# A change to a kernel

A Trainium2 kernel in Tile for eight cores. Each change is traced through the code before it is run; then its result is given, and at the end why.

## The inputs

From the reference program:

~~~python
kernel_name = 'mk_conv_preact_d1_conv_nchw384_r2_1af4f1'
_drawn_inputs = setup_float32
def setup_float32(seed: int=0):
    np.random.seed(seed)
    _w = jnp.asarray
    def _rec_inputs():
        import jax
        import jax.numpy as jnp
        _gk = jax.random.key(0)
        x = -0.0003483 + 1 * jax.random.normal(jax.random.fold_in(_gk, 1), (16, 192, 48, 48), jnp.float32)
        return x
    x = _rec_inputs()
    def _L0_conv_setup():
        import jax, jax.numpy as jnp
        import numpy as np
        EPS = 1e-12
        key = jax.random.key(0)
        k1, k2, k3 = jax.random.split(key, 3)
        b, c, H, W = (16, 192, 48, 48)
        heads = 8
        x = jax.random.normal(k1, (b, c, H, W), dtype=jnp.float32)
        w_qkv = jax.random.normal(k2, (c, 3 * c), dtype=jnp.float32) / np.sqrt(c)
        temperature = jnp.ones((1, heads, 1, 1), dtype=jnp.float32)
        w_out = jax.random.normal(k3, (c, c), dtype=jnp.float32) / np.sqrt(c)
        b_out = jnp.zeros((c,), dtype=jnp.float32)
        return {'x': x, 'w_qkv': w_qkv, 'temperature': temperature, 'w_out': w_out, 'b_out': b_out}
    _L0_conv_all = _L0_conv_setup()
    _L0_conv_in = {k: v for k, v in _L0_conv_all.items() if k in ('w_qkv', 'temperature', 'w_out', 'b_out')}
    del _L0_conv_all
    return {'x': x, 'L0_conv_w_qkv': _L0_conv_in['w_qkv'], 'L0_conv_temperature': _L0_conv_in['temperature'], 'L0_conv_w_out': _L0_conv_in['w_out'], 'L0_conv_b_out': _L0_conv_in['b_out']}
def setup_float32(seed=0):
    import zlib
    import numpy as np
    out = dict(_drawn_inputs(seed))
    spreads = {'L0_conv_temperature': (1.0, 0.2), 'L0_conv_b_out': (0.0, 0.1)}
    factors = {}
    for name, (base, spread) in spreads.items():
        noise = np.random.default_rng([zlib.crc32(name.encode()), seed]).standard_normal(out[name].shape)
        drawn = base * np.exp(spread * noise) if base else spread * noise
        out[name] = jnp.asarray(drawn.astype(out[name].dtype))
    for name, factor in factors.items():
        out[name] = (out[name] * factor).astype(out[name].dtype)
    return out
def setup_inputs():
    return {k: jnp.asarray(v).astype(jnp.bfloat16) for k, v in setup_float32(0).items()}
~~~

## The kernel

This version passes the check below.

~~~python
import numpy as np
import ml_dtypes
from concourse import mybir
from concourse import bass
from concourse.masks import make_identity
from concourse.libnrt import (
    PhysicalAddress,
    get_dma_mask_from_physical,
    logical_to_physical_core_id,
)
BF = mybir.dt.bfloat16
F32 = mybir.dt.float32
ALU = mybir.AluOpType
ACTF = mybir.ActivationFunctionType
ENG = mybir.EngineType
AX = mybir.AxisListType
PSUM = bass.MemoryType.PSUM
NB = 2
N = 2304
CH = 96
NBLK = N // 128
CUTS = ((0, 384, 896, 1408, 1856, N), (0, 768, 1536, 1920, N))
GROUPS = ((1,), (4, 5), (2, 3), (6, 7))
LSC = 2.0**24
BIG = 2.0**46
ROWK = float(np.sqrt(1.0 / (72.0 * N)))
def input_shard_spec():
    return {"x": (("core_a", "core_b", "hbm"), None, None, None)}
def _senders(arm):
    base = arm.logical - arm.logical % 8
    dst = logical_to_physical_core_id(base, arm.node_id_4)
    masks = {}
    for r in range(1, 8):
        src = logical_to_physical_core_id(base + r, arm.node_id_4)
        masks[r] = get_dma_mask_from_physical(src, dst)
    pa = PhysicalAddress.from_phys(dst, node_id=arm.node_id_4)
    return masks, dict(pid=pa.pnc, routing_id=pa.rid)
def _constants(nc):
    ident = np.eye(CH, dtype=np.float32)
    grp = np.arange(CH) // 6
    same = (grp[:, None] == grp[None, :]).astype(np.float32)
    f32 = np.concatenate([ident, same / (6.0 * N)], axis=1)
    hsel = (np.arange(CH)[None, :] // 24 == np.arange(4)[:, None]).astype(np.float32)
    b16 = np.zeros((CH, 5 * CH), np.float32)
    b16[:, 0:CH] = same
    b16[:, CH : 2 * CH] = same - 12.0 * ident
    b16[0, 2 * CH : 3 * CH] = 1.0
    b16[1:5, 2 * CH : 3 * CH] = hsel
    for t in range(2):
        b16[0, (3 + t) * CH : (4 + t) * CH] = -BIG
        b16[1:5, (3 + t) * CH : (4 + t) * CH] = BIG * hsel
    bf = lambda a: np.ascontiguousarray(a).astype(ml_dtypes.bfloat16)
    return (
        nc.inline_tensor(np.ascontiguousarray(f32), name="tab_f32"),
        nc.inline_tensor(bf(b16), name="tab_b16"),
    )
def kernel(tc, ins, outs):
    nc = tc.nc
    x, wqkv, temp = ins["x"], ins["L0_conv_w_qkv"], ins["L0_conv_temperature"]
    wout, bout = ins["L0_conv_w_out"], ins["L0_conv_b_out"]
    xv = x.rearrange("b (t p) h w -> b p t (h w)", t=2)
    ov = outs[0].rearrange("(r b) (t p) h w -> b p r t (h w)", b=NB, t=2)
    tab_f, tab_b = _constants(nc)
    with (
        tc.sbuf_pool(name="cst", bufs=1) as cst,
        tc.sbuf_pool(name="big", bufs=1) as big,
        tc.sbuf_pool(name="wk", bufs=2) as wk,
        tc.tile_pool(name="ps", bufs=2, space=PSUM) as ps,
    ):
        recv = []
        for b in range(NB):
            for p in range(len(CUTS[b]) - 1):
                w = CUTS[b][p + 1] - CUTS[b][p]
                recv.append([big.tile([CH, len(g), 2, w], BF, name=f"recv{b}_{p}_{g[0]}") for g in GROUPS])
        flat = [t for row in recv for t in row]
        identb = cst.tile([CH, CH], BF, name="identb")
        make_identity(nc, identb[:])
        xs = [big.tile([CH, 2, N], BF, name=f"x{b}") for b in range(NB)]
        for k, (a, e) in enumerate(
            ((0, 256), (256, 768), (768, 1280), (1280, 1792), (1792, N))
        ):
            (nc.scalar if k in (1, 3) else nc.sync).dma_start(
                out=xs[0][:, :, a:e], in_=xv[0, :, :, a:e]
            )
        nc.scalar.preload_act_table_set("natural_log_exp_and_others")
        tf = cst.tile([CH, 2 * CH], F32, name="tf")
        nc.sync.dma_start(out=tf[:], in_=tab_f[:])
        tb = cst.tile([CH, 5 * CH], BF, name="tb")
        nc.sync.dma_start(out=tb[:], in_=tab_b[:])
        wsb = cst.tile([CH, 2, 576], BF, name="wsb")
        nc.sync.dma_start(out=wsb[:], in_=wqkv.rearrange("(t p) j -> p t j", t=2))
        tmp = cst.tile([CH, 8], BF, name="tmp")
        bo = cst.tile([1, 192], BF, name="bo")
        with nc.allow_non_contiguous_dma(reason="eight values on every partition"):
            nc.scalar.dma_start(
                out=tmp[:], in_=temp.rearrange("a h c d -> a (h c d)").to_broadcast([CH, 8])
            )
        nc.scalar.dma_start(out=bo[:], in_=bout.rearrange("(a j) -> a j", a=1))
        wo = cst.tile([CH, 2, 192], BF, name="wo")
        nc.sync.dma_start(out=wo[:], in_=wout.rearrange("(t p) j -> p t j", t=2))
        for a, e in ((0, N // 2), (N // 2, N)):
            nc.sync.dma_start(out=xs[1][:, :, a:e], in_=xv[1, :, :, a:e])
        pid = nc.sync.partition_id()
        identf = tf[:, 0:CH]
        bd = tf[:, CH : 2 * CH]
        rowc = tb[:, 0 : 2 * CH].rearrange("p (k c) -> p k c", k=2)
        warm = cst.tile([128, 256], BF, name="warm")
        nc.vector.memset(warm[:], 0.0)
        xts = []
        for b in range(NB):
            xt = big.tile([128, NBLK, 193], BF, name=f"xt{b}")
            nc.vector.memset(xt[:, :, 192:193], 1.0)
            xts.append(xt)
        ones = cst.tile([CH, CH], BF, name="ones")
        nc.gpsimd.memset(ones[:], 1.0)
        epsc = cst.tile([CH, 3], F32, name="epsc")
        nc.gpsimd.memset(epsc[:, 0:1], 1e-5)
        nc.gpsimd.memset(epsc[:, 1:2], float(np.log(2.0) * 12))
        nc.gpsimd.memset(epsc[:, 2:3], 2.0**-63)
        res = [
            [
                big.tile([CH, 2, CUTS[b][p + 1] - CUTS[b][p]], BF, name=f"res{b}_{p}")
                for p in range(len(CUTS[b]) - 1)
            ]
            for b in range(NB)
        ]
        wvt = cst.tile([CH, 2, 192], BF, name="wvt")
        wkt = cst.tile([CH, 2, 192], BF, name="wkt")
        for i in range(2):
            nc.gpsimd.tensor_tensor(
                wkt[:, i].rearrange("p (h d) -> p h d", h=8),
                wsb[:, i, 192:384].rearrange("p (h d) -> p h d", h=8),
                tmp[:].rearrange("p (h a) -> p h a", a=1).to_broadcast([CH, 8, 24]),
                ALU.mult,
            )
        ga, gb = [None, None], [None, None]
        class Unit:
            def __init__(self, b, k, m):
                self.b, self.k, self.m = b, k, m
            def tr(self, tag="py"):
                self.pt = ps.tile([128, 2, 2, CH], BF, name="pt", tag=tag, bufs=2)
                for j in range(self.m):
                    for t in range(2):
                        nc.tensor.transpose(
                            self.pt[:, j, t, :],
                            xs[self.b][:, t, (self.k + j) * 128 : (self.k + j + 1) * 128],
                            identb[:],
                        )
            def ev(self, eng):
                dst = xts[self.b][:, self.k : self.k + self.m, 0:192]
                src = self.pt[:, 0 : self.m].rearrange("p m t c -> p m (t c)")
                if eng == "v":
                    nc.vector.tensor_copy(dst, src)
                else:
                    nc.scalar.copy(dst, src)
            def mm(self):
                b, xt = self.b, xts[self.b]
                if self.k == 0:
                    ga[b] = ps.tile([CH, 193], F32, name="ga", tag="ga", bufs=1)
                    gb[b] = ps.tile([CH, 193], F32, name="gb", tag="gb", bufs=1)
                for j in range(self.k, self.k + self.m):
                    sp = j == NBLK - 1
                    nc.tensor.matmul(
                        ga[b][:], lhsT=xt[:, j, 0:CH], rhs=xt[:, j], start=j == 0, stop=sp,
                        skip_group_check=True,
                    )
                    nc.tensor.matmul(
                        gb[b][:, CH:193], lhsT=xt[:, j, CH:192], rhs=xt[:, j, CH:193],
                        start=j == 0, stop=sp, skip_group_check=True,
                    )
        units = [[Unit(b, 2 * u, 2) for u in range(NBLK // 2)] for b in range(NB)]
        def dummy(k, w=128):
            wp = ps.tile([128, 256], F32, name="wp", tag="t", bufs=2)
            for _ in range(k):
                nc.tensor.matmul(
                    wp[:, 0:w], lhsT=warm[:, 0:128], rhs=warm[:, 0:w], start=True, stop=True
                )
        def pv_tr():
            pv[0] = ps.tile([CH, 2, 2, CH], BF, name="pv", tag="py", bufs=2)
            for t in range(2):
                for ct in range(2):
                    nc.tensor.transpose(
                        pv[0][:, t, ct, :],
                        wsb[:, ct, 384 + CH * t : 384 + CH * (t + 1)],
                        identb[:],
                    )
        def pv_ev():
            nc.vector.tensor_copy(wvt[:].rearrange("p t (c k) -> p t c k", c=2), pv[0][:])
        pv = [None]
        def chain(b, at):
            a, bb = ga[b], gb[b]
            sb = wk.tile([CH, 2], BF, name="sb")
            st = wk.tile([CH, 2, 2], F32, name="st")
            junk = wk.tile([CH, CH], BF, name="junk")
            raw = wk.tile([CH, CH], F32, name="raw")
            nc.scalar.copy(sb[:, 1:2], bb[:, 192:193])
            nc.vector.tensor_copy(st[:, 0, 0:1], a[:, 192:193])
            nc.vector.scalar_tensor_tensor(
                junk[:], a[:, 0:CH], 1.0, identf, ALU.mult, ALU.mult, accum_out=st[:, 1, 0:1]
            )
            nc.scalar.copy(raw[:], a[:, CH:192])
            nc.scalar.copy(sb[:, 0:1], a[:, 192:193])
            nc.vector.tensor_copy(st[:, 0, 1:2], bb[:, 192:193])
            nc.vector.scalar_tensor_tensor(
                junk[:], bb[:, CH:192], 1.0, identf, ALU.mult, ALU.mult, accum_out=st[:, 1, 1:2]
            )
            at("stats")
            rp = ps.tile([1, 2, 2, CH], F32, name="rp", tag="sm", bufs=2)
            for t in range(2):
                nc.tensor.matmul(
                    rp[:, :, t, :], lhsT=sb[:, t : t + 1], rhs=rowc, start=True, stop=True,
                    skip_group_check=True,
                )
            nc.tensor.matmul(
                bb[:, 0:CH], lhsT=raw[:], rhs=identf, start=False, stop=False,
                skip_group_check=True,
            )
            so = ps.tile([CH, 2, 2], F32, name="so", tag="sm", bufs=2)
            nc.tensor.matmul(so[:], lhsT=bd, rhs=st[:], start=True, stop=True)
            rw = wk.tile([1, 2, 2, CH], BF, name="rw")
            nc.scalar.activation(rw[:], rp[:], ACTF.Copy, scale=ROWK)
            at("so")
            dv = wk.tile([CH, 2], F32, name="dv")
            mq = wk.tile([CH, 2], F32, name="mq")
            nm = wk.tile([CH, 2], BF, name="nm")
            for t in range(2):
                nc.vector.tensor_scalar(
                    mq[:, t : t + 1], so[:, 0, t : t + 1], so[:, 0, t : t + 1],
                    so[:, 1, t : t + 1], ALU.mult, ALU.subtract,
                )
            nc.vector.tensor_scalar(nm[:], so[:, 0, :], -1.0, None, ALU.mult)
            nc.scalar.activation(dv[:], mq[:], ACTF.Ln, scale=-1.0, bias=epsc[:, 0:1])
            nc.scalar.activation(dv[:], dv[:], ACTF.Exp, scale=-0.5)
            at("var")
            for k in range(2):
                ra, rb = rw[:, k], rw[:, 1 - k]
                nc.tensor.matmul(
                    a[:, 0:192], lhsT=ra[:, 0], rhs=rb.rearrange("p t c -> p (t c)"),
                    start=False, stop=k == 1, skip_group_check=True,
                )
                nc.tensor.matmul(
                    bb[:, 0:192], lhsT=ra[:, 1], rhs=rb.rearrange("p t c -> p (t c)"),
                    start=False, stop=k == 1, skip_group_check=True,
                )
            gs = wk.tile([CH, 2, 192], BF, name="gs")
            nc.vector.tensor_scalar(gs[:, 0], a[:, 0:192], dv[:, 0:1], None, ALU.mult)
            nc.scalar.mul(gs[:, 1], bb[:, 0:192], dv[:, 1:2])
            dw = wk.tile([CH, 2, 384], BF, name="dw")
            dk = wk.tile([CH, 2, 192], BF, name="dk")
            for i in (1, 0):
                nc.vector.tensor_scalar(
                    dw[:, i], wsb[:, i, 0:384], dv[:, i : i + 1], None, ALU.mult
                )
                nc.scalar.mul(dk[:, i], wkt[:, i], dv[:, i : i + 1])
            at("gs")
            tk = ps.tile([CH, 2, 192], F32, name="tk", tag="t", bufs=2)
            tp = ps.tile([CH, 2, 192], F32, name="tp", tag="t", bufs=2)
            for dst, c in ((tk, 192), (tp, 0)):
                for i in range(2):
                    for j in range(2):
                        nc.tensor.matmul(
                            dst[:, i], lhsT=gs[:, j, CH * i : CH * (i + 1)],
                            rhs=wsb[:, j, c : c + 192], start=j == 0, stop=j == 1,
                            skip_group_check=True,
                        )
            sp = ps.tile([CH, 386], F32, name="sp", tag="sm", bufs=2)
            nc.tensor.matmul(
                sp[:, 0:192], lhsT=tb[0:5, 2 * CH : 3 * CH], rhs=tb[0:5, 3 * CH : 5 * CH],
                start=True, stop=False, skip_group_check=True,
            )
            at("T")
            tq = wk.tile([CH, 2, 192], BF, name="tq")
            prk = wk.tile([CH, 2, 192], BF, name="prk")
            prq = wk.tile([CH, 2, 192], BF, name="prq")
            nc.vector.tensor_tensor(prk[:], tk[:], dw[:, :, 192:384], ALU.mult)
            for i in range(2):
                nc.scalar.copy(tq[:, i], tp[:, i])
                nc.vector.tensor_tensor(prq[:, i], tq[:, i], dw[:, i, 0:192], ALU.mult)
            at("pr")
            for i in range(2):
                for t in range(2):
                    nc.tensor.matmul(
                        sp[:, 384 + t : 385 + t],
                        lhsT=prk[:, i, CH * t : CH * (t + 1)], rhs=ones[:, 0:1],
                        start=False, stop=False, skip_group_check=True,
                    )
            for i in range(2):
                for t in range(2):
                    nc.tensor.matmul(
                        sp[:, CH * t : CH * (t + 1)],
                        lhsT=dk[:, i, CH * t : CH * (t + 1)],
                        rhs=tq[:, i, CH * t : CH * (t + 1)],
                        start=False, stop=False, skip_group_check=True,
                    )
            for i in range(2):
                nc.tensor.matmul(
                    sp[:, 192:384], lhsT=ones[:], rhs=prq[:, i],
                    start=False, stop=i == 1, skip_group_check=True,
                )
            at("norm")
            nr = wk.tile([CH, 194], F32, name="nr")
            nc.scalar.activation(nr[:], sp[:, 192:386], ACTF.Ln, scale=LSC, bias=epsc[:, 2:3])
            nc.scalar.activation(nr[:], nr[:], ACTF.Exp, scale=-0.5, bias=epsc[:, 1:2])
            nrk = wk.tile([CH, 2], F32, name="nrk")
            lo = wk.tile([CH, 2, CH], F32, name="lo")
            lj = wk.tile([CH, 2, CH], F32, name="lj")
            ng = wk.tile([CH, 2], F32, name="ng")
            ex = wk.tile([CH, 2, CH], BF, name="ex")
            sm = wk.tile([CH, 2], F32, name="smx")
            aa = wk.tile([CH, 2, CH], BF, name="aa")
            at("rn")
            nc.vector.scalar_tensor_tensor(
                lo[:].rearrange("p t c -> p (t c)"), nr[:, 0:192], 1e12, sp[:, 0:192],
                ALU.min, ALU.mult,
            )
            nc.vector.tensor_scalar(nrk[:], nr[:, 192:194], 1e12, -1.0, ALU.min, ALU.mult)
            for t in range(2):
                nc.vector.tensor_scalar(
                    lj[:, t], lo[:, t], nrk[:, t : t + 1], None, ALU.mult, ALU.min,
                    accum_out=ng[:, t : t + 1],
                )
                nc.scalar.activation(
                    ex[:, t], lj[:, t], ACTF.Exp, scale=-1.0,
                    bias=ng[:, t : t + 1], accum_out=sm[:, t : t + 1],
                )
            at("exp")
            for t in range(2):
                nc.vector.reciprocal(sm[:, t : t + 1], sm[:, t : t + 1])
                nc.vector.tensor_scalar(aa[:, t], ex[:, t], sm[:, t : t + 1], None, ALU.mult)
            at("aa")
            ct = wk.tile([CH, 2, 192], BF, name="ct")
            ms = wk.tile([CH, 2, 192], BF, name="ms")
            cps = [ps.tile([CH, 192], F32, name="cp", tag="sm", bufs=2) for _ in range(2)]
            mps = [ps.tile([CH, 192], F32, name="mp", tag="t", bufs=2) for _ in range(2)]
            for t in range(2):
                nc.tensor.matmul(cps[t][:], lhsT=aa[:, t], rhs=wvt[:, t], start=True, stop=True)
                nc.scalar.copy(ct[:, t], cps[t][:])
            at("ct")
            for t in range(2):
                for i in range(2):
                    nc.tensor.matmul(
                        mps[i][:], lhsT=ct[:, t, CH * i : CH * (i + 1)], rhs=wo[:, t],
                        start=t == 0, stop=t == 1, skip_group_check=True,
                    )
            ys = first(b)
            at("mp")
            nc.vector.tensor_scalar(ms[:, 0], mps[0][:], dv[:, 0:1], None, ALU.mult)
            nc.scalar.mul(ms[:, 1], mps[1][:], dv[:, 1:2])
            at("ms")
            bp = ps.tile([CH, 2], F32, name="bp", tag="sm", bufs=2)
            for t in range(2):
                nc.tensor.matmul(
                    bp[:, t : t + 1], lhsT=bo[:, CH * t : CH * (t + 1)], rhs=ones[0:1, 0:1],
                    start=t == 0, stop=False, skip_group_check=True,
                )
            bias = wk.tile([CH, 2], F32, name="bias")
            outp[b] = (ms, bias)
            part(b, ys, 0, 0)
            for i in range(2):
                for t in range(2):
                    nc.tensor.matmul(
                        bp[:, t : t + 1], lhsT=ms[:, i, CH * t : CH * (t + 1)],
                        rhs=nm[:, i : i + 1], start=False, stop=i == 1, skip_group_check=True,
                    )
            part(b, ys, 0, 1)
            part(b, ys, 1, 0)
            part(b, ys, 1, 1)
            nc.vector.tensor_copy(bias[:], bp[:])
            evac(b, 0, 0, ys, False)
        outp = [None, None]
        def span(b, p, c):
            w = CUTS[b][p + 1] - CUTS[b][p]
            n = -(-w // 512)
            w //= n
            lo = CUTS[b][p] + c * w
            return n, w, lo, lo + w
        def part(b, ys, t, i, p=0, c=0, start=None, stop=None):
            n, w, lo, hi = span(b, p, c)
            nc.tensor.matmul(
                ys[t][:, 0:w], lhsT=outp[b][0][:, i, CH * t : CH * (t + 1)],
                rhs=xs[b][:, i, lo:hi], start=(i == 0 and t == 0) if start is None else start,
                stop=i == 1,
            )
        def first(b):
            n, w, lo, hi = span(b, 0, 0)
            ys = [
                ps.tile([CH, 512], F32, name="y", tag=("py", "sm")[t], bufs=2) for t in range(2)
            ]
            nc.tensor.matmul(
                ys[1][:, 0:w], lhsT=identb[:], rhs=xs[b][:, 1, lo:hi], start=True, stop=False
            )
            return ys
        def evac(b, p, c, ys, add, stage=None):
            n, w, lo, hi = span(b, p, c)
            bias = outp[b][1]
            dst = res[b][p][:, :, c * w : (c + 1) * w]
            if stage in (None, 1):
                nc.vector.scalar_tensor_tensor(
                    dst[:, 0], ys[0][:, 0:w], bias[:, 0:1], xs[b][:, 0, lo:hi], ALU.add, ALU.add
                )
            if stage in (None, 2):
                nc.scalar.activation(dst[:, 1], ys[1][:, 0:w], ACTF.Identity, bias=bias[:, 1:2])
            if stage in (None, 3):
                if add:
                    nc.vector.tensor_tensor(dst[:, 1], dst[:, 1], xs[b][:, 1, lo:hi], ALU.add)
                if c == n - 1:
                    send(b, p)
        def apply(b, p, c):
            ys = []
            for t in range(2):
                ys.append(ps.tile([CH, 512], F32, name="y", tag=("py", "t")[t], bufs=2))
                for i in range(2):
                    part(b, ys, t, i, p, c, i == 0)
            evac(b, p, c, ys, True)
        def send(b, p):
            s = b * (len(CUTS[0]) - 1) + p
            for arm in tc.SwitchCoreId([ENG.Pool], n=256):
                masks, to = _senders(arm)
                r = arm.logical % 8
                if r:
                    g = next(k for k, q in enumerate(GROUPS) if r in q)
                    cc.remote_dma(
                        recv[s][g][:, r - GROUPS[g][0]], res[b][p][:],
                        remote_sem=cc.sems[len(GROUPS) * s + g], dma_engine_mask=masks[r], **to,
                    )
                elif s == 0:
                    cc.wait_entry_barrier(synchronizes=[])
        def collect(b, p, g):
            s = b * (len(CUTS[0]) - 1) + p
            for arm in tc.SwitchCoreId([ENG.Pool], n=256):
                masks, to = _senders(arm)
                if arm.logical % 8 == 0:
                    cc.wait_inc(
                        cc.sems[len(GROUPS) * s + g],
                        sum(bin(masks[q]).count("1") for q in GROUPS[g]),
                        acquire=[recv[s][g][:]],
                    )
            lo, hi = CUTS[b][p], CUTS[b][p + 1]
            for k, r in enumerate(GROUPS[g]):
                nc.sync.dma_start(
                    out=ov[b][:, r, :, lo:hi], in_=recv[s][g][:, k], cond=(pid == 0)
                )
        def own(b, p):
            lo, hi = CUTS[b][p], CUTS[b][p + 1]
            nc.sync.dma_start(out=ov[b][:, 0, :, lo:hi], in_=res[b][p][:], cond=(pid == 0))
        U = units[1]
        hooks0 = {
            "stats": lambda: (U[0].tr(), dummy(6), U[0].ev("a")),
            "so": lambda: (U[1].tr(), dummy(2), pv_tr()),
            "var": lambda: (U[1].ev("v"), pv_ev()),
            "gs": lambda: (dummy(8), U[2].tr()),
            "T": lambda: U[0].mm(),
            "pr": lambda: U[2].ev("a"),
            "norm": lambda: (
                U[3].tr("t"), U[4].tr("t"), U[1].mm(), U[5].tr(), U[2].mm(),
                U[3].ev("v"), U[4].ev("v"),
            ),
            "rn": lambda: (U[5].ev("a"), U[3].mm(), U[6].tr(), U[4].mm(), U[5].mm()),
            "exp": lambda: (U[6].ev("v"), U[7].tr(), U[6].mm()),
            "aa": lambda: U[7].ev("v"),
            "ct": lambda: U[8].tr(),
            "mp": lambda: U[7].mm(),
            "ms": lambda: U[8].ev("v"),
        }
        keep = {}
        def late(p, stage):
            if stage == 0:
                ys = keep[p] = [
                    ps.tile([CH, 512], F32, name="y", tag=("py", "t")[t], bufs=2) for t in range(2)
                ]
                for t in range(2):
                    for i in range(2):
                        part(0, ys, t, i, p, 0, i == 0)
            else:
                evac(0, p, 0, keep[p], True, stage)
        hooks1 = {
            "stats": lambda: dummy(12),
            "so": lambda: dummy(10),
            "gs": lambda: dummy(10),
            "T": lambda: dummy(8),
            "norm": lambda: (late(3, 0), late(4, 0), late(3, 1)),
            "rn": lambda: late(3, 2),
            "exp": lambda: late(3, 3),
            "aa": lambda: (late(4, 2), late(4, 1), late(4, 3)),
            "ct": lambda: dummy(4),
            "mp": lambda: dummy(6),
        }
        with tc.collective(
            replica_groups=[list(range(8))], shared_outs=[t[:] for t in flat],
            sems=len(GROUPS) * len(recv),
        ) as cc:
            with tc.manual_schedule(engines={ENG.PE, ENG.DVE, ENG.Activation, ENG.Pool, ENG.SP}):
                dummy(9, 256)
                live = []
                for k, u in enumerate(units[0]):
                    u.tr(("py", "sm")[k % 2])
                    u.ev("v")
                    if k == 0:
                        dummy(3)
                    live.append(u)
                    if len(live) > 2:
                        live.pop(0).mm()
                for u in live:
                    u.mm()
                chain(0, lambda k: hooks0.get(k, lambda: None)())
                apply(0, 1, 0)
                U[8].mm()
                apply(0, 2, 0)
                chain(1, lambda k: hooks1.get(k, lambda: None)())
                for p, c in ((0, 1), (1, 0), (1, 1), (2, 0), (3, 0)):
                    apply(1, p, c)
                for b, seq in (
                    (0, "O0 A0 O1 B0 A1 O2 C0 D0 A2 B1 B2 C1 D1 C2 D2 O3 A3 B3 O4 A4 B4 C3 D3"),
                    (1, "O0 A0"),
                    (0, "C4 D4"),
                    (1, "O1 A1 B0 C0 D0 O2 A2 B1 O3 A3 C1 D1 B2 B3 C2 D2 C3 D3"),
                ):
                    for k, p in ((e[0], int(e[1])) for e in seq.split()):
                        if k == "O":
                            own(b, p)
                        else:
                            collect(b, p, "ABCD".index(k))
~~~

## The check

Each version is built for the chip and then run in the instruction-level simulator with its race detector on. The run must end, and the outputs must be finite and agree with the reference within bounds. A version can fail by a data race, a semaphore race, a deadlock, NaN or inf, wrong values, a read of memory that it has not written, or a refusal by the build. The simulator fills memory that was never written with NaN and refuses most reads of bytes that still belong to an earlier tile. Tile gives a tile its slot at its first write; tiles of one tag take their slots in the order in which the code first writes them, while other ready work may be reordered; a deadlock over slots is found when the kernel is built. The race detector takes semaphore waits and drains, with what follows from them, as order. Queue order serves between TensorE's matmuls and transposes, except in the row-tile case below; on another engine it does not order a compute instruction's write after an earlier compute instruction's read, whatever the distance. It also counts as data races, when nothing orders them, two engines on one PSUM bank and 32-partition quadrant, reads included; two matmuls from different row tiles of one tiling mode into one bank and quadrant; and two Pool instructions in which different Q7 cores both read or both write the same 16 partitions, the cores being counted from each operand's start partition. A wait on an engine's compute instruction covers its earlier compute instructions. Most reads of SBUF or PSUM bytes last written under another tensor's name are refused, padding included.

## Change 1, to the kernel above

~~~diff
--- before.py
+++ after.py
@@ -20,10 +20,12 @@
 CH = 96
 NBLK = N // 128
 CUTS = ((0, 384, 896, 1408, 1856, N), (0, 768, 1536, 1920, N))
+PIECES = ((0, 256), (256, 768), (768, 1280), (1280, 1792), (1792, N))
+SQP = (1, 2)
 GROUPS = ((1,), (4, 5), (2, 3), (6, 7))
 LSC = 2.0**24
 BIG = 2.0**46
-ROWK = float(np.sqrt(1.0 / (72.0 * N)))
+ROWK = float(np.sqrt(N / 72.0))
 def input_shard_spec():
     return {"x": (("core_a", "core_b", "hbm"), None, None, None)}
 def _senders(arm):
@@ -39,7 +41,7 @@
     ident = np.eye(CH, dtype=np.float32)
     grp = np.arange(CH) // 6
     same = (grp[:, None] == grp[None, :]).astype(np.float32)
-    f32 = np.concatenate([ident, same / (6.0 * N)], axis=1)
+    f32 = np.concatenate([ident, same / 6.0], axis=1)
     hsel = (np.arange(CH)[None, :] // 24 == np.arange(4)[:, None]).astype(np.float32)
     b16 = np.zeros((CH, 5 * CH), np.float32)
     b16[:, 0:CH] = same
@@ -76,12 +78,8 @@
         identb = cst.tile([CH, CH], BF, name="identb")
         make_identity(nc, identb[:])
         xs = [big.tile([CH, 2, N], BF, name=f"x{b}") for b in range(NB)]
-        for k, (a, e) in enumerate(
-            ((0, 256), (256, 768), (768, 1280), (1280, 1792), (1792, N))
-        ):
-            (nc.scalar if k in (1, 3) else nc.sync).dma_start(
-                out=xs[0][:, :, a:e], in_=xv[0, :, :, a:e]
-            )
+        for a, e in PIECES:
+            nc.sync.dma_start(out=xs[0][:, :, a:e], in_=xv[0, :, :, a:e])
         nc.scalar.preload_act_table_set("natural_log_exp_and_others")
         tf = cst.tile([CH, 2 * CH], F32, name="tf")
         nc.sync.dma_start(out=tf[:], in_=tab_f[:])
@@ -190,33 +188,49 @@
         def chain(b, at):
             a, bb = ga[b], gb[b]
             sb = wk.tile([CH, 2], BF, name="sb")
-            st = wk.tile([CH, 2, 2], F32, name="st")
-            junk = wk.tile([CH, CH], BF, name="junk")
+            mv = wk.tile([CH, 2, 2], F32, name="mv")
+            m2 = wk.tile([CH, 2], F32, name="m2")
             raw = wk.tile([CH, CH], F32, name="raw")
-            nc.scalar.copy(sb[:, 1:2], bb[:, 192:193])
-            nc.vector.tensor_copy(st[:, 0, 0:1], a[:, 192:193])
-            nc.vector.scalar_tensor_tensor(
-                junk[:], a[:, 0:CH], 1.0, identf, ALU.mult, ALU.mult, accum_out=st[:, 1, 0:1]
-            )
-            nc.scalar.copy(raw[:], a[:, CH:192])
-            nc.scalar.copy(sb[:, 0:1], a[:, 192:193])
-            nc.vector.tensor_copy(st[:, 0, 1:2], bb[:, 192:193])
-            nc.vector.scalar_tensor_tensor(
-                junk[:], bb[:, CH:192], 1.0, identf, ALU.mult, ALU.mult, accum_out=st[:, 1, 1:2]
-            )
+            if b == 0:
+                for t in range(2):
+                    nc.vector.bn_aggr(mv[:, :, t], bns[:, t, : 30 - 6 * t])
+                nc.vector.tensor_tensor(m2[:], mv[:, 0], mv[:, 0], ALU.mult)
+                nc.vector.tensor_copy(sb[:], mv[:, 0])
+                nc.scalar.copy(raw[:], a[:, CH:192])
+            else:
+                junk = wk.tile([CH, CH], BF, name="junk")
+                nc.scalar.mul(sb[:, 1:2], bb[:, 192:193], 1.0 / N)
+                nc.vector.tensor_scalar(mv[:, 0, 0:1], a[:, 192:193], 1.0 / N, None, ALU.mult)
+                nc.vector.scalar_tensor_tensor(
+                    junk[:], a[:, 0:CH], 1.0 / N, identf, ALU.mult, ALU.mult,
+                    accum_out=mv[:, 1, 0:1],
+                )
+                nc.scalar.copy(raw[:], a[:, CH:192])
+                nc.scalar.mul(sb[:, 0:1], a[:, 192:193], 1.0 / N)
+                nc.vector.tensor_scalar(mv[:, 0, 1:2], bb[:, 192:193], 1.0 / N, None, ALU.mult)
+                nc.vector.scalar_tensor_tensor(
+                    junk[:], bb[:, CH:192], 1.0 / N, identf, ALU.mult, ALU.mult,
+                    accum_out=mv[:, 1, 1:2],
+                )
             at("stats")
             rp = ps.tile([1, 2, 2, CH], F32, name="rp", tag="sm", bufs=2)
             for t in range(2):
                 nc.tensor.matmul(
                     rp[:, :, t, :], lhsT=sb[:, t : t + 1], rhs=rowc, start=True, stop=True,
                     skip_group_check=True,
+                )
+            so = ps.tile([CH, 2, 2], F32, name="so", tag="sm", bufs=2)
+            nc.tensor.matmul(
+                so[:], lhsT=bd, rhs=mv[:], start=True, stop=b == 1, skip_group_check=True
+            )
+            if b == 0:
+                nc.tensor.matmul(
+                    so[:, 1], lhsT=bd, rhs=m2[:], start=False, stop=True, skip_group_check=True
                 )
             nc.tensor.matmul(
                 bb[:, 0:CH], lhsT=raw[:], rhs=identf, start=False, stop=False,
                 skip_group_check=True,
             )
-            so = ps.tile([CH, 2, 2], F32, name="so", tag="sm", bufs=2)
-            nc.tensor.matmul(so[:], lhsT=bd, rhs=st[:], start=True, stop=True)
             rw = wk.tile([1, 2, 2, CH], BF, name="rw")
             nc.scalar.activation(rw[:], rp[:], ACTF.Copy, scale=ROWK)
             at("so")
@@ -243,15 +257,17 @@
                     start=False, stop=k == 1, skip_group_check=True,
                 )
             gs = wk.tile([CH, 2, 192], BF, name="gs")
-            nc.vector.tensor_scalar(gs[:, 0], a[:, 0:192], dv[:, 0:1], None, ALU.mult)
-            nc.scalar.mul(gs[:, 1], bb[:, 0:192], dv[:, 1:2])
+            nc.vector.tensor_copy(gs[:, 0], a[:, 0:192])
+            nc.scalar.copy(gs[:, 1], bb[:, 0:192])
             dw = wk.tile([CH, 2, 384], BF, name="dw")
             dk = wk.tile([CH, 2, 192], BF, name="dk")
-            for i in (1, 0):
+            for c in (192, 0):
                 nc.vector.tensor_scalar(
-                    dw[:, i], wsb[:, i, 0:384], dv[:, i : i + 1], None, ALU.mult
-                )
-                nc.scalar.mul(dk[:, i], wkt[:, i], dv[:, i : i + 1])
+                    dw[:, 0, c : c + 192], wsb[:, 0, c : c + 192], dv[:, 0:1], None, ALU.mult
+                )
+                nc.scalar.mul(dw[:, 1, c : c + 192], wsb[:, 1, c : c + 192], dv[:, 1:2])
+            nc.vector.tensor_scalar(dk[:, 0], wkt[:, 0], dv[:, 0:1], None, ALU.mult)
+            nc.scalar.mul(dk[:, 1], wkt[:, 1], dv[:, 1:2])
             at("gs")
             tk = ps.tile([CH, 2, 192], F32, name="tk", tag="t", bufs=2)
             tp = ps.tile([CH, 2, 192], F32, name="tp", tag="t", bufs=2)
@@ -260,7 +276,7 @@
                     for j in range(2):
                         nc.tensor.matmul(
                             dst[:, i], lhsT=gs[:, j, CH * i : CH * (i + 1)],
-                            rhs=wsb[:, j, c : c + 192], start=j == 0, stop=j == 1,
+                            rhs=dw[:, j, c : c + 192], start=j == 0, stop=j == 1,
                             skip_group_check=True,
                         )
             sp = ps.tile([CH, 386], F32, name="sp", tag="sm", bufs=2)
@@ -367,6 +383,33 @@
             part(b, ys, 1, 1)
             nc.vector.tensor_copy(bias[:], bp[:])
             evac(b, 0, 0, ys, False)
+        bns = cst.tile([CH, 2, 30], F32, name="bns")
+        sq = cst.tile([CH, 2, len(SQP)], F32, name="sq")
+        sqt = cst.tile([CH, len(SQP)], F32, name="sqt")
+        nc.gpsimd.memset(bns[:, 1, 18:24], 512.0)
+        def squares(p):
+            lo, hi = PIECES[p]
+            k = SQP.index(p)
+            nc.scalar.activation(
+                res[0][1][:, 1, 0 : hi - lo], xs[0][:, 1, lo:hi], ACTF.Square, accum_out=sq[:, 1, k : k + 1]
+            )
+        def moments(p):
+            lo, hi = PIECES[p]
+            nc.vector.bn_stats(bns[:, 0, 6 * p : 6 * p + 6], xs[0][:, 0, lo:hi])
+            if p in SQP:
+                k = SQP.index(p)
+                nc.vector.tensor_scalar(
+                    res[0][2][:, 1, 0 : hi - lo], xs[0][:, 1, lo:hi], 1.0, None, ALU.mult, ALU.add,
+                    accum_out=sq[:, 0, k : k + 1],
+                )
+            else:
+                k = 6 * (p if p == 0 else p - len(SQP))
+                nc.vector.bn_stats(bns[:, 1, k : k + 6], xs[0][:, 1, lo:hi])
+            if p == 3:
+                tri = bns[:, 1, 18:24].rearrange("p (k e) -> p k e", e=3)
+                nc.vector.tensor_scalar(tri[:, :, 1], sq[:, 0], 1.0 / 512, None, ALU.mult)
+                nc.vector.tensor_tensor(sqt[:], sq[:, 0], tri[:, :, 1], ALU.mult)
+                nc.vector.tensor_tensor(tri[:, :, 2], sq[:, 1], sqt[:], ALU.subtract)
         outp = [None, None]
         def span(b, p, c):
             w = CUTS[b][p + 1] - CUTS[b][p]
@@ -494,7 +537,11 @@
                 live = []
                 for k, u in enumerate(units[0]):
                     u.tr(("py", "sm")[k % 2])
-                    u.ev("v")
+                    u.ev("a")
+                    if k in (2, 4):
+                        squares(k // 2)
+                    if k % 2 == 0:
+                        moments(k // 2)
                     if k == 0:
                         dummy(3)
                     live.append(u)
~~~

### Trace

1. Hunks in diff order:
   - Constants: adds `PIECES` and `SQP`; `ROWK` becomes sqrt(N/72).
   - `bd` becomes same/6, without the 1/N.
   - All five x[0] loads go on `nc.sync`.
   - `chain` head: `st` becomes `mv`, plus `m2`. For b=0 the statistics come from `bns` through `bn_aggr`; for b=1 from the Gram PSUM, scaled by 1/N. The `so` matmul (tag "sm") moves ahead of the `bb[:, 0:CH]` matmul, and b=0 gets a second `so` matmul.
   - `gs` becomes a plain copy. `dw` and `dk` are split between DVE and ACT, and `tk`/`tp` use `dw` as rhs.
   - New `bns` [96,2,30], `sq` [96,2,2], `sqt` [96,2], `squares` and `moments`, with scratch in `res[0][1]` and `res[0][2]`.
   - First loop: evacuation moves to ACT, and the new calls are added.

2. Scale constants. Old: sum·sqrt(1/(72N)). New: `sb` holds sum/N and `ROWK` is sqrt(N/72), so (sum/N)·sqrt(N/72) = sum·sqrt(1/(72N)). The row values are equal, so the rank-one corrections into `a` and `bb` keep their scale.

3. Loads. `PIECES` repeats the old five ranges and covers 0 to 2304. `xs[0]` is still wholly written. Only the issuing queue differs, and Tile orders each reader on its load.

4. Loop trips. `k % 2 == 0` gives `moments(0..4)` at k=0,2,4,6,8; `k in (2, 4)` gives `squares(1)` and `squares(2)`.
   - k=0: `bn_stats` on 256 columns fills `bns[:,0,0:6]` and `bns[:,1,0:6]`.
   - k=2, p=1: t=0 goes to 6:12; for t=1, DVE puts the sum in `sq[:,0,0]` and ACT the squares in `sq[:,1,0]`.
   - k=4, p=2: t=0 goes to 12:18; `sq[:,0,1]` and `sq[:,1,1]` are filled.
   - k=6, p=3: t=0 goes to 18:24; for t=1, 6·(3-2)=6, so 6:12. Then the `tri` block runs.
   - k=8, p=4: t=0 goes to 24:30; t=1 goes to 12:18.
   
   Every `bn_stats` call takes at most 512 columns.

5. Is an unwritten part of `bns` read? `bn_aggr` takes `: 30 - 6 * t`: 30 for t=0, all written, and 24 for t=1. In the latter, 0:18 come from p=0,3,4 and 18:24 from the memset plus `tri`. Words 24:30 of t=1 are never written and never read. The bytes are covered.

6. Hand-made triples: the memset sets both counts to 512, `tri[:,:,1]` is sum/512, and `tri[:,:,2]` is sumsq - sum·mean, that is count·variance. With (count, mean, count·variance) per triple, the total is 256+512+512+2·512=2304. The Trainium skill does not state the layout of these statistics. The six words per call and the triple stride fit this layout, and nothing printed contradicts it.

7. Do `tri` reads precede `squares(2)`? The ACT write of `sq[:,1,1]` is issued at k=4 and the DVE read at k=6; Tile tracks the read after the write across engines. The DVE chain `tri[:,:,1]`, `sqt`, `tri[:,:,2]` is read-after-write on one engine. The Trainium skill warns that the pipeline drain does not make that safe without a semaphore; Tile generates those semaphores, as no line is in a critical section. `tri` and the Pool memset are write-after-write on tracked tiles.

8. Accumulating forms. `None, ALU.mult, ALU.add` with `accum_out` has the form of the `lj` line, which uses `ALU.min`; it gives x·1 and a running sum into F32. `Square` with `accum_out` sums the fp32 results along the free dimension. No bf16 accumulation arises.

9. Scratch. `res[0][1]` is 384..896, 512 wide; `res[0][2]` is 896..1408, 512 wide. Both scratch writes take exactly 512. `apply(0, 1, 0)` and `apply(0, 2, 0)` later rewrite [:,1] in full through the ACT Identity, each before its own buffer's `send`. The second is ACT over an earlier DVE write, a dependency through the tile's name. No stale value leaves the core.

10. `so`, b=0. `mv[:,0]` is the mean and `mv[:,1]` the variance. The first matmul, start=True, writes all four columns; the second, start=False on `so[:, 1]`, adds bd·mean². Its columns have their bits set, and no other `first_mm` enters that bank between. So `so[:,1]` = E[x²] averaged over the group, and `mq` = mean²-E[x²] = -var, as before.

11. `so`, b=1. `mv[:,0]` is sum/N; the diagonal is weighted by 1.0/N through `identf`, giving E[x²]. With same/6 this equals the old same/(6N) on sums. All four `mv` words are written: two by `tensor_scalar`, two by `accum_out`.

12. Could moving `so` ahead of `bb[:, 0:CH]` upset slots? "sm" first writes remain `rp` then `so`, so the order is unchanged. The matmul into `bb` still waits on `raw`; its columns 0:96 were cleared by the j==0 start over the whole bank, and start=False overwrites there.

13. For b=0 the removed `bb`/`a` statistics reads take only their own waits with them: `raw` still reads `a` after the Gram matmuls. PSUM sharing by PE, ACT and DVE on one bank stays serialised by bank tracking.

14. `gs` unscaled: `tk[:,i]` = Σj gs_jᵀ·dw_j, and dw_j = diag(dv_j)·wsb_j, the same product as diag scaling on the left operand. c=192 selects k and c=0 selects q. The loop `for c in (192, 0)` fills `dw` halves 0 and 1 in both ranges, and the two lines after it fill `dk` halves 0 and 1. Entries of a few thousand are ordinary in bf16.

15. First-loop evacuation on ACT: `pt` in "py"/"sm" alternates as before and is released after the ACT copy. Does ACT wait in a cycle? `squares` waits only on its load and on earlier scratch, and `moments(3)` on `squares(2)`, issued earlier. No cycle forms.

16. Space, per partition: recv 129,024; xs 18,432; xt 13,896; res 18,432; cst 7,644; wk 2×11,408=22,816. The sum is 210,244 before; 32-byte rounding adds about 570. New: bns 256, sq 32, sqt 32, m2 64, giving about 211,200 against about 208 KiB. It fits by about 1.8 KB.

17. Legality: the Pool memset is SBUF only; DVE two-input operations start at partition 0; `mv[:, :, t]` is a stepped SBUF output of two words. The Trainium skill does not state operand forms for `bn_aggr`, so a refusal of the two-dimensional input remains a small residual risk.

18. Weighing: no printed line yields a fault. The riskiest access is `bn_aggr` on `bns[:, 1, 0:24]` with its hand-filled triples; the memset to 512.0 together with the `if p == 3` block closes it. The forecast is a pass, with wrong values or a build refusal around these statistics as the remaining doubt.

Verdict before the run: it passes the check (chance of passing: 80 in 100).

### Result

The version passed the check.

## Why change 1 passed

A near version read memory that it had not written, or went out of bounds:

~~~text
concourse.bass_interp.WorkerFailure: Worker process crashed during simulation: 1 (exit code 1), 2 (exit code 1), 3 (exit code 1), 4 (exit code 1), 5 (exit code 1), 7 (exit code 1), 8 (exit code 1)
Worker 1 raised RuntimeError: Attempt to read data for sbuf tensor sq_197 (id: 68) accessed memory that's uninitialized
(The other workers' errors are in this exception's `raised`, and on stderr.)
~~~

From that version to this one:

~~~diff
--- before.py
+++ after.py
@@ -536,6 +536,4 @@
                 dummy(9, 256)
                 live = []
-                for p in range(len(PIECES)):
-                    moments(p)
                 for k, u in enumerate(units[0]):
                     u.tr(("py", "sm")[k % 2])
@@ -543,4 +541,6 @@
                     if k in (2, 4):
                         squares(k // 2)
+                    if k % 2 == 0:
+                        moments(k // 2)
                     if k == 0:
                         dummy(3)
~~~

The easiest place to break is `sq`. Its DVE half, `sq[:, 0]`, is filled inside `moments(1)` and `moments(2)`. Its ACT half, `sq[:, 1]`, is filled only by `squares(1)` and `squares(2)`. `moments(3)` reads both, the ACT half in `nc.vector.tensor_tensor(tri[:, :, 2], sq[:, 1], sqt[:], ALU.subtract)`.

In the passing loop `squares(k // 2)` is called at k=2 and k=4, and `if k % 2 == 0: moments(k // 2)` reaches `moments(3)` at k=6. The writes are therefore issued before the read, and Tile records a dependency across ACT and DVE.

The near version ran `for p in range(len(PIECES)): moments(p)` before that loop, so the subtract came ahead of both `squares` calls and had no earlier writer to wait for. Its message, uninitialized `sq_197`, fits that read. The instruction is not named, but the other two reads of `sq` take `sq[:, 0]`, which `moments(1)` and `moments(2)` had already written, so only the subtract is left. The deciding rule, that a DVE instruction may not read SBUF memory never written, comes from the check and the message; the order comes from the code.

The other half of `bns`, read through `: 30 - 6 * t`, is complete: t=1 reads words 0 to 24, and its words 24 to 30 stay unwritten and unread.

The trace in hindsight. The forecast was right. Step 4's loop trips and step 7's question about `squares(2)` decided it; step 15 repeats the order. Step 18 ranks the hand-filled triples as riskiest and credits the memset and the `if p == 3` block; the near run shows that the position of the `moments` calls protects them as well, which step 7 had covered. Step 6 rested on a guessed statistics layout, and step 17 left open whether `bn_aggr` takes its input shape. The pass settles both for this build and simulator, within the check's bounds. Step 16's total, recounted, is 211,200 bytes of about 208 KiB, leaving about 1,600. No chip run is shown.

To carry over. When statistics are split between two engines by helper functions, list for each helper call which words it writes and reads, and check in issue order that every word has its writer before the call that combines them.
